# First full raw-Bass kernel for the two-layer pre-norm graph block: a five-engine software pipeline over sixteen groups of four graphs, with split float32r products

A Trainium2 kernel in raw Bass, reviewed for correctness before it was run.

## The reference

~~~python
import numpy as np
import jax
import jax.numpy as jnp
def _softmax(x, axis=-1):
    return jax.nn.softmax(x, axis=axis)
def _gelu(x):
    return jax.nn.gelu(x, approximate=True)
def _silu(x):
    return jax.nn.silu(x)
def _sigmoid(x):
    return jax.nn.sigmoid(x)
def _layernorm(x, axis=-1, eps=1e-05):
    m = jnp.mean(x, axis=axis, keepdims=True)
    v = jnp.var(x, axis=axis, keepdims=True)
    return (x - m) / jnp.sqrt(v + eps)
def _scatter_add(tgt, idx, src, axis=0):
    return tgt.at[idx].add(src)
def _segment_sum(src, seg, n):
    return jax.ops.segment_sum(src, seg, n)
kernel_name = 'mk_adj_preln_d2_adj_r2_f9196b'
def setup_inputs(seed: int=0):
    np.random.seed(seed)
    _w = jnp.asarray
    def _rec_inputs():
        import jax
        import jax.numpy as jnp
        _gk = jax.random.key(seed)
        x = 7.22e-05 + 1 * jax.random.normal(jax.random.fold_in(_gk, 1), (64, 128, 128), jnp.float32)
        _a = jax.random.bernoulli(jax.random.fold_in(_gk, 2), 0.03125, (64, 128, 128))
        _a = jnp.logical_or(_a, jnp.swapaxes(_a, -1, -2))
        _a = jnp.logical_or(_a, jnp.eye(128, dtype=bool))
        _af = _a.astype(jnp.float32)
        adj = _af
        return (x, adj)
    x, adj = _rec_inputs()
    def _L0_gnn_setup():
        import jax, jax.numpy as jnp
        import numpy as np
        from jax import lax
        DIM = 128
        EPS = 1e-05
        def _bn(h, g, b, m, v):
            scale = g / jnp.sqrt(v + EPS)
            return h * scale[None, :, None] + (b - m * scale)[None, :, None]
        def _conv1d(h, w, pad):
            return lax.conv_general_dilated(h, w, window_strides=(1,), padding=[(pad, pad)], dimension_numbers=('NCH', 'OIH', 'NCH'))
        key = jax.random.key(seed)
        ks = jax.random.split(key, 16)
        bs, n, d = (16, 1024, DIM)
        s = 0.05
        return {'x': jax.random.normal(ks[0], (bs, n, d), jnp.float32), 'mask': jnp.ones((bs, n, n), jnp.float32), 'w_se': jax.random.normal(ks[1], (3, d), jnp.float32) * s, 'b_se': jnp.zeros((3,), jnp.float32), 'conv1_w': jax.random.normal(ks[2], (d, d, 1), jnp.float32) * s, 'bn1_g': jnp.ones((d,), jnp.float32), 'bn1_b': jnp.zeros((d,), jnp.float32), 'bn1_m': jnp.zeros((d,), jnp.float32), 'bn1_v': jnp.ones((d,), jnp.float32), 'conv2_w': jax.random.normal(ks[3], (d, d, 17), jnp.float32) * s, 'bn2_g': jnp.ones((d,), jnp.float32), 'bn2_b': jnp.zeros((d,), jnp.float32), 'bn2_m': jnp.zeros((d,), jnp.float32), 'bn2_v': jnp.ones((d,), jnp.float32), 'w_msg': jax.random.normal(ks[4], (d, d), jnp.float32) * s, 'b_msg': jnp.zeros((d,), jnp.float32), 'w_ih': jax.random.normal(ks[5], (3 * d, 2 * d), jnp.float32) * s, 'b_ih': jnp.zeros((3 * d,), jnp.float32), 'w_hh': jax.random.normal(ks[6], (3 * d, d), jnp.float32) * s, 'b_hh': jnp.zeros((3 * d,), jnp.float32)}
    _L0_gnn_all = _L0_gnn_setup()
    _L0_gnn_in = {k: v for k, v in _L0_gnn_all.items() if k in ('w_se', 'b_se', 'conv1_w', 'bn1_g', 'bn1_b', 'bn1_m', 'bn1_v', 'conv2_w', 'bn2_g', 'bn2_b', 'bn2_m', 'bn2_v', 'w_msg', 'b_msg', 'w_ih', 'b_ih', 'w_hh', 'b_hh')}
    del _L0_gnn_all
    def _L1_gnn_setup():
        import jax, jax.numpy as jnp
        import numpy as np
        key = jax.random.key(seed)
        k1, k2, k3, k4 = jax.random.split(key, 4)
        B, N, F_in, F_out = (8, 1024, 128, 128)
        x = jax.random.normal(k1, (B, N, F_in), dtype=jnp.float32)
        adj = jax.random.uniform(k2, (B, N, N), dtype=jnp.float32)
        stdv = 1.0 / np.sqrt(F_out)
        weight = jax.random.uniform(k3, (F_in, F_out), dtype=jnp.float32, minval=-stdv, maxval=stdv)
        bias = jax.random.uniform(k4, (F_out,), dtype=jnp.float32, minval=-stdv, maxval=stdv)
        return {'x': x, 'adj': adj, 'weight': weight, 'bias': bias}
    _L1_gnn_all = _L1_gnn_setup()
    _L1_gnn_in = {k: v for k, v in _L1_gnn_all.items() if k in ('weight', 'bias')}
    del _L1_gnn_all
    return {'x': x, 'adj': adj, 'L0_gnn_w_se': _L0_gnn_in['w_se'], 'L0_gnn_b_se': _L0_gnn_in['b_se'], 'L0_gnn_conv1_w': _L0_gnn_in['conv1_w'], 'L0_gnn_bn1_g': _L0_gnn_in['bn1_g'], 'L0_gnn_bn1_b': _L0_gnn_in['bn1_b'], 'L0_gnn_bn1_m': _L0_gnn_in['bn1_m'], 'L0_gnn_bn1_v': _L0_gnn_in['bn1_v'], 'L0_gnn_conv2_w': _L0_gnn_in['conv2_w'], 'L0_gnn_bn2_g': _L0_gnn_in['bn2_g'], 'L0_gnn_bn2_b': _L0_gnn_in['bn2_b'], 'L0_gnn_bn2_m': _L0_gnn_in['bn2_m'], 'L0_gnn_bn2_v': _L0_gnn_in['bn2_v'], 'L0_gnn_w_msg': _L0_gnn_in['w_msg'], 'L0_gnn_b_msg': _L0_gnn_in['b_msg'], 'L0_gnn_w_ih': _L0_gnn_in['w_ih'], 'L0_gnn_b_ih': _L0_gnn_in['b_ih'], 'L0_gnn_w_hh': _L0_gnn_in['w_hh'], 'L0_gnn_b_hh': _L0_gnn_in['b_hh'], 'L1_gnn_weight': _L1_gnn_in['weight'], 'L1_gnn_bias': _L1_gnn_in['bias']}
def reference(x, adj, L0_gnn_w_se, L0_gnn_b_se, L0_gnn_conv1_w, L0_gnn_bn1_g, L0_gnn_bn1_b, L0_gnn_bn1_m, L0_gnn_bn1_v, L0_gnn_conv2_w, L0_gnn_bn2_g, L0_gnn_bn2_b, L0_gnn_bn2_m, L0_gnn_bn2_v, L0_gnn_w_msg, L0_gnn_b_msg, L0_gnn_w_ih, L0_gnn_b_ih, L0_gnn_w_hh, L0_gnn_b_hh, L1_gnn_weight, L1_gnn_bias):
    import jax
    import jax.numpy as jnp
    def _L0_gnn_ref(x, mask, w_se, b_se, conv1_w, bn1_g, bn1_b, bn1_m, bn1_v, conv2_w, bn2_g, bn2_b, bn2_m, bn2_v, w_msg, b_msg, w_ih, b_ih, w_hh, b_hh):
        import jax, jax.numpy as jnp
        import numpy as np
        from jax import lax
        DIM = 128
        EPS = 1e-05
        def _bn(h, g, b, m, v):
            scale = g / jnp.sqrt(v + EPS)
            return h * scale[None, :, None] + (b - m * scale)[None, :, None]
        def _conv1d(h, w, pad):
            return lax.conv_general_dilated(h, w, window_strides=(1,), padding=[(pad, pad)], dimension_numbers=('NCH', 'OIH', 'NCH'))
        d = x.shape[-1]
        xc = jnp.transpose(x, (0, 2, 1))
        h = _bn(_conv1d(xc, conv1_w, 0), bn1_g, bn1_b, bn1_m, bn1_v)
        h = jax.nn.relu(h)
        h = _bn(_conv1d(h, conv2_w, 8), bn2_g, bn2_b, bn2_m, bn2_v)
        x_conv = jnp.transpose(jax.nn.relu(h + xc), (0, 2, 1))
        s = x @ w_se.T + b_se
        sq = jnp.sum(s * s, axis=-1)
        dist = sq[:, :, None] + sq[:, None, :] - 2.0 * jnp.einsum('bnd,bmd->bnm', s, s)
        A = jnp.exp(-dist) * mask
        msg = jax.nn.relu(x @ w_msg.T + b_msg)
        x_nmp = jnp.einsum('bnm,bmd->bnd', A, msg)
        x_in = jnp.concatenate([x_conv, x_nmp], axis=-1)
        gi = x_in @ w_ih.T + b_ih
        gh = x @ w_hh.T + b_hh
        gi_r, gi_z, gi_n = (gi[..., :d], gi[..., d:2 * d], gi[..., 2 * d:])
        gh_r, gh_z, gh_n = (gh[..., :d], gh[..., d:2 * d], gh[..., 2 * d:])
        r = jax.nn.sigmoid(gi_r + gh_r)
        z = jax.nn.sigmoid(gi_z + gh_z)
        nn_ = jnp.tanh(gi_n + r * gh_n)
        return (1.0 - z) * nn_ + z * x
    def _L1_gnn_ref(x, adj, weight, bias):
        import jax, jax.numpy as jnp
        import numpy as np
        support = jnp.einsum('bni,io->bno', x, weight)
        out = jnp.einsum('bnm,bmo->bno', adj, support)
        return out + bias
    h = jnp.maximum(_layernorm(x, axis=-1), 0.0)
    x = x + _L0_gnn_ref(h, adj, L0_gnn_w_se, L0_gnn_b_se, L0_gnn_conv1_w, L0_gnn_bn1_g, L0_gnn_bn1_b, L0_gnn_bn1_m, L0_gnn_bn1_v, L0_gnn_conv2_w, L0_gnn_bn2_g, L0_gnn_bn2_b, L0_gnn_bn2_m, L0_gnn_bn2_v, L0_gnn_w_msg, L0_gnn_b_msg, L0_gnn_w_ih, L0_gnn_b_ih, L0_gnn_w_hh, L0_gnn_b_hh)
    h = jnp.maximum(_layernorm(x, axis=-1), 0.0)
    x = x + _L1_gnn_ref(h, adj, L1_gnn_weight, L1_gnn_bias)
    return x
_drawn_inputs = setup_inputs
def setup_inputs(seed=0):
    import zlib
    import numpy as np
    out = dict(_drawn_inputs(seed))
    spreads = {'L0_gnn_b_se': (0.0, 0.8),
     'L0_gnn_bn1_g': (1.0, 0.6),
     'L0_gnn_bn1_b': (0.0, 0.404),
     'L0_gnn_bn1_m': (0.0, 0.412),
     'L0_gnn_bn1_v': (1.0, 0.6),
     'L0_gnn_bn2_g': (1.0, 0.6),
     'L0_gnn_bn2_b': (0.0, 0.532),
     'L0_gnn_bn2_m': (0.0, 0.519),
     'L0_gnn_bn2_v': (1.0, 0.6),
     'L0_gnn_b_msg': (0.0, 0.1),
     'L0_gnn_b_ih': (0.0, 0.1),
     'L0_gnn_b_hh': (0.0, 0.323)}
    factors = {'L1_gnn_bias': 2.957}
    for name, (base, spread) in spreads.items():
        noise = np.random.default_rng([zlib.crc32(name.encode()), seed]).standard_normal(out[name].shape)
        drawn = base * np.exp(spread * noise) if base else spread * noise
        out[name] = jnp.asarray(drawn.astype(out[name].dtype))
    for name, factor in factors.items():
        out[name] = (out[name] * factor).astype(out[name].dtype)
    return out
~~~

## The kernel

A first version; none has passed the check yet.

The kernel keeps all 64 graphs' features and adjacency in SBUF and works in groups of four, so every tile is 512 columns wide. Each step normalises one group, runs conv1, the message path and distances for the next, conv2 and the gate products for a third, and the GRU tail and second layer for a fourth, with hand-placed semaphores between engines. The large products split each operand into a rounded float32r part and its remainder and sum three passes. Squared distances come from one nine-row matmul, and sigmoid is computed through tanh so that one activation table serves the kernel.

~~~python
import concourse.bass as bass
from concourse import mybir
from contextlib import ExitStack
F32 = mybir.dt.float32
F32R = mybir.dt.float32r
ALU = mybir.AluOpType
ACT = mybir.ActivationFunctionType
B, N, D = 64, 128, 128
GG = 4
W = GG * N
NG = B // GG
TAPS = 17
PAD = TAPS // 2
EPS = 1e-5
SE = 9
SE2 = 32
V_G1, V_B1, V_M1, V_V1, V_G2, V_B2, V_M2, V_V2, V_IR, V_IZ, V_IN, V_HR, V_HZ, V_HN, V_SX, V_ST, V_SA = range(17)
NV = 17
CHUNKS = ((0, 5), (5, 9), (9, 13), (13, 17))
def gnn_kernel(nc, x_in, adj_in, vec_in, early_in, conv_in, gate_in, late_in, out):
    ctx = ExitStack()
    with ctx:
        def sb(name, shape, dt=F32):
            return ctx.enter_context(nc.sbuf_tensor(name, shape, dt))
        def pb(name):
            return ctx.enter_context(nc.psum_tensor(name, [128, 512], F32))
        def sem(name):
            return ctx.enter_context(nc.semaphore(name))
        x_all = sb("x_all", [128, B * D])
        adj_all = sb("adj_all", [128, B * N])
        vec = sb("vec", [128, NV])
        early = sb("early", [128, 3 * D])
        early_hi = sb("early_hi", [128, 2 * D], F32R)
        early_lo = sb("early_lo", [128, 2 * D], F32R)
        conv = sb("conv", [128, TAPS * D])
        conv_hi = sb("conv_hi", [128, TAPS * D], F32R)
        conv_lo = sb("conv_lo", [128, TAPS * D], F32R)
        gate = conv[:, 0:9 * D]
        gate_hi = sb("gate_hi", [128, 9 * D], F32R)
        gate_lo = sb("gate_lo", [128, 9 * D], F32R)
        late = sb("late", [128, D + 2 * W])
        w_msg = early[:, 2 * D:3 * D]
        w_l1 = late[:, 0:D]
        msg_bias = late[:, D:D + W]
        l1_bias = late[:, D + W:D + 2 * W]
        neg_half = sb("neg_half", [128, GG])
        bn_var = sb("bn_var", [128, 2])
        bn_rs = sb("bn_rs", [128, 2])
        bn_a = sb("bn_a", [128, 2])
        bn_t = sb("bn_t", [128, 2])
        bn_b = sb("bn_b", [128, 2])
        rz_s = sb("rz_s", [128, 2])
        rz_b = sb("rz_b", [128, 2])
        hn_b = sb("hn_b", [128, 1])
        st1 = sb("st1", [128, GG, 6])
        mv1 = sb("mv1", [128, GG, 2])
        ve1 = sb("ve1", [128, GG])
        rs1 = sb("rs1", [128, GG])
        hn = sb("hn", [128, W])
        hT = [sb(f"hT{i}", [128, W]) for i in range(2)]
        hTb = [sb(f"hTb{i}", [128, W]) for i in range(2)]
        h_hi = [sb(f"h_hi{i}", [128, W], F32R) for i in range(2)]
        h_lo = [sb(f"h_lo{i}", [128, W], F32R) for i in range(2)]
        c1 = sb("c1", [128, GG, N])
        c1_hi = [sb(f"c1_hi{i}", [128, GG, N + 2 * PAD], F32R) for i in range(2)]
        c1_lo = [sb(f"c1_lo{i}", [128, GG, N + 2 * PAD], F32R) for i in range(2)]
        sx = sb("sx", [SE2 + SE, W])
        sy = sb("sy", [SE2 + SE, W])
        left = sb("left", [SE, W])
        right = sb("right", [SE, W])
        expd = sb("expd", [128, W])
        attT = sb("attT", [128, W])
        msg_t = sb("msg_t", [128, W])
        msg = sb("msg", [128, W])
        n_hi = [sb(f"n_hi{i}", [128, W], F32R) for i in range(2)]
        n_lo = [sb(f"n_lo{i}", [128, W], F32R) for i in range(2)]
        ct = sb("ct", [128, W])
        xc_hi = sb("xc_hi", [128, W], F32R)
        xc_lo = sb("xc_lo", [128, W], F32R)
        tr = sb("tr", [128, W])
        tz = sb("tz", [128, W])
        ghn = sb("ghn", [128, W])
        u = sb("u", [128, W])
        v = sb("v", [128, W])
        nn = sb("nn", [128, W])
        dif = sb("dif", [128, W])
        zw = sb("zw", [128, W])
        oT = sb("oT", [128, W])
        x1 = sb("x1", [128, W])
        x1b = sb("x1b", [128, W])
        st2 = sb("st2", [128, GG, 6])
        mv2 = sb("mv2", [128, GG, 2])
        ve2 = sb("ve2", [128, GG])
        rs2 = sb("rs2", [128, GG])
        hn2 = sb("hn2", [128, W])
        h2 = sb("h2", [128, W])
        uT = sb("uT", [128, W])
        ident = sb("ident", [128, 128])
        pF = pb("pF")
        pH = pb("pH")
        pC = pb("pC")
        pR, pZ, pI, pN = pb("pR"), pb("pZ"), pb("pI"), pb("pN")
        x_loaded = [sem(f"x_loaded{i}") for i in range(2)]
        adj_loaded = [sem(f"adj_loaded{i}") for i in range(2)]
        vec_loaded, early_loaded, conv_loaded, gate_loaded, late_loaded = map(
            sem, ("vec_loaded", "early_loaded", "conv_loaded", "gate_loaded", "late_loaded"))
        stored = sem("stored")
        half_set, var_set, bnrs_set, bna_set, bnt_set, bnb_set, rzs_set, vecs_set = map(
            sem, ("half_set", "var_set", "bnrs_set", "bna_set", "bnt_set", "bnb_set", "rzs_set", "vecs_set"))
        ident_zero, ident_set, pads_set = map(sem, ("ident_zero", "ident_set", "pads_set"))
        early_rounded, early_split, conv_rounded, conv_split, gate_rounded, gate_split = map(
            sem, ("early_rounded", "early_split", "conv_rounded", "conv_split", "gate_rounded", "gate_split"))
        st1_set, mv1_set, ve1_set, rs1_set, hn_set = map(sem, ("st1_set", "mv1_set", "ve1_set", "rs1_set", "hn_set"))
        hT_placed, hT_set, hhi_set, hlo_set, hTb_set = map(
            sem, ("hT_placed", "hT_set", "hhi_set", "hlo_set", "hTb_set"))
        conv1_done, c1_set, c1hi_set, c1lo_set = map(sem, ("conv1_done", "c1_set", "c1hi_set", "c1lo_set"))
        s_done, sy_set, lr_set = map(sem, ("s_done", "sy_set", "lr_set"))
        dist_done, exp_set, att_set = map(sem, ("dist_done", "exp_set", "att_set"))
        msg_done, msgt_set, msg_set = map(sem, ("msg_done", "msgt_set", "msg_set"))
        nmp_done, nhi_set, nlo_set = map(sem, ("nmp_done", "nhi_set", "nlo_set"))
        conv2_done, ct_set, xchi_set, xclo_set = map(sem, ("conv2_done", "ct_set", "xchi_set", "xclo_set"))
        gates_done = sem("gates_done")
        ghn_set, tz_set, u_set, v_set, nn_set, dif_set, zw_set, oT_set = map(
            sem, ("ghn_set", "tz_set", "u_set", "v_set", "nn_set", "dif_set", "zw_set", "oT_set"))
        o_placed, x1_set, st2_set, mv2_set, ve2_set, rs2_set, hn2_set, h2_set, x1b_set = map(
            sem, ("o_placed", "x1_set", "st2_set", "mv2_set", "ve2_set", "rs2_set", "hn2_set", "h2_set", "x1b_set"))
        uT_done, uT_set, l1_done, out_set = map(sem, ("uT_done", "uT_set", "l1_done", "out_set"))
        def have(eng, s, n):
            if not isinstance(n, int) or n > 0:
                eng.wait_ge(s, n)
        def steps(eng, step, first=-2):
            for t in range(first, 2):
                step(t, t // 2, t % 2)
            with eng.Fori(1, NG // 2 - 1) as u:
                step(2 * u, u, 0)
                step(2 * u + 1, u, 1)
            for t in range(NG - 2, NG + 1):
                step(t, t // 2, t % 2)
        def live(t, k=0):
            return not isinstance(t, int) or 0 <= t + k < NG
        def cols(g):
            return bass.ds(g * W, W)
        def graph(g, j):
            return bass.ds(g * W + j * N, N)
        def loaded(eng, pair, u, par, k):
            eng.wait_ge(pair[(par + k) % 2], 16 * (u + (par + k) // 2 + 1))
        block = ctx.enter_context(nc.Block())
        @block.sync
        def _(sp):
            sp.dma_start(x_all[:, 0:W], x_in[:, 0:W]).then_inc(x_loaded[0], 16)
            sp.dma_start(early[:], early_in).then_inc(early_loaded, 16)
            sp.dma_start(x_all[:, W:2 * W], x_in[:, W:2 * W]).then_inc(x_loaded[1], 16)
            sp.dma_start(conv[:], conv_in).then_inc(conv_loaded, 16)
            sp.wait_ge(conv_split, 1)
            sp.dma_start(gate, gate_in).then_inc(gate_loaded, 16)
            def load(t, u, par):
                loaded(sp, x_loaded, u, par, 2)
                sp.dma_start(x_all[:, cols(t + 4)], x_in[:, cols(t + 4)]).then_inc(x_loaded[par], 16)
                loaded(sp, adj_loaded, u, par, 2)
                sp.dma_start(adj_all[:, cols(t + 4)], adj_in[:, cols(t + 4)]).then_inc(adj_loaded[par], 16)
            def step(t, u, par):
                if live(t, 4) and not (isinstance(t, int) and t + 4 < 2):
                    load(t, u, par)
                if live(t, -1):
                    sp.wait_ge(out_set, t)
                    sp.dma_start(out[:, cols(t - 1)], x_all[:, cols(t - 1)]).then_inc(stored, 16)
            for t in range(-2, 2):
                step(t, t // 2, t % 2)
            with sp.Fori(1, NG // 2 - 2) as u:
                step(2 * u, u, 0)
                step(2 * u + 1, u, 1)
            for t in range(NG - 4, NG + 1):
                step(t, t // 2, t % 2)
            sp.wait_ge(stored, 16 * NG)
        @block.tensor
        def _(pe):
            def split_product(acc, w_hi, w_lo, m_hi, m_lo, start, stop):
                pe.matmul(acc, w_hi, m_hi, start=start, stop=False)
                pe.matmul(acc, w_hi, m_lo, start=False, stop=False)
                return pe.matmul(acc, w_lo, m_hi, start=False, stop=stop)
            def conv2_taps(par, lo, hi):
                for k in range(lo, hi):
                    last = split_product(pC[:], conv_hi[:, k * D:(k + 1) * D], conv_lo[:, k * D:(k + 1) * D],
                                         c1_hi[par][:, :, k:k + N], c1_lo[par][:, :, k:k + N],
                                         start=k == 0, stop=k == TAPS - 1)
                return last
            def gate_part(acc, part, which, m_hi, m_lo, start, stop):
                w = slice((3 * part + which) * D, (3 * part + which + 1) * D)
                return split_product(acc[:], gate_hi[:, w], gate_lo[:, w], m_hi[:], m_lo[:], start, stop)
            def step(t, u, par):
                a, g, d = t + 1, t, t - 1
                other = 1 - par
                if live(t, 1):
                    if isinstance(t, int) and t == -1:
                        pe.wait_ge(ident_set, 1)
                    have(pe, hn_set, a + 1)
                    have(pe, nlo_set, a)
                    for j in range(GG):
                        last = pe.transpose(pF[:, j * N:(j + 1) * N], hn[:, j * N:(j + 1) * N], ident[:])
                    last.then_inc(hT_placed, 1)
                if live(t):
                    if isinstance(t, int) and t == 0:
                        pe.wait_ge(conv_split, 1)
                        pe.wait_ge(pads_set, 1)
                    have(pe, c1lo_set, g + 1)
                    have(pe, ct_set, g)
                    conv2_taps(par, *CHUNKS[0])
                    conv2_taps(par, *CHUNKS[1])
                if live(t, 1):
                    if isinstance(t, int) and t == -1:
                        pe.wait_ge(early_split, 1)
                    have(pe, hlo_set, a + 1)
                    have(pe, out_set, a - 2)
                    split_product(pH[:], early_hi[:, 0:D], early_lo[:, 0:D], h_hi[other][:], h_lo[other][:],
                                  True, True).then_inc(conv1_done, 1)
                    split_product(pF[:], early_hi[:, D:2 * D], early_lo[:, D:2 * D], h_hi[other][:], h_lo[other][:],
                                  True, True).then_inc(s_done, 1)
                if live(t):
                    conv2_taps(par, *CHUNKS[2])
                if live(t, -1):
                    have(pe, oT_set, d + 1)
                    if live(t, 1):
                        have(pe, c1_set, a + 1)
                    for j in range(GG):
                        last = pe.transpose(pH[:, j * N:(j + 1) * N], oT[:, j * N:(j + 1) * N], ident[:])
                    last.then_inc(o_placed, 1)
                if live(t, 1):
                    have(pe, sy_set, a + 1)
                    for j in range(GG):
                        last = pe.matmul(pF[:, j * N:(j + 1) * N], hT[other][:, j * N:(j + 1) * N], w_msg,
                                         start=True, stop=True)
                    last.then_inc(msg_done, 1)
                if live(t):
                    conv2_taps(par, *CHUNKS[3]).then_inc(conv2_done, 1)
                if live(t, 1):
                    have(pe, lr_set, a + 1)
                    have(pe, msgt_set, a + 1)
                    for j in range(GG):
                        last = pe.matmul(pF[:, j * N:(j + 1) * N], left[:, j * N:(j + 1) * N],
                                         right[:, j * N:(j + 1) * N], start=True, stop=True)
                    last.then_inc(dist_done, 1)
                if live(t):
                    if isinstance(t, int) and t == 0:
                        pe.wait_ge(gate_split, 1)
                    have(pe, v_set, g)
                    have(pe, tz_set, g)
                    gate_part(pN, 2, 2, h_hi[par], h_lo[par], True, True)
                    gate_part(pR, 2, 0, h_hi[par], h_lo[par], True, False)
                    gate_part(pZ, 2, 1, h_hi[par], h_lo[par], True, False)
                    have(pe, nlo_set, g + 1)
                    gate_part(pR, 1, 0, n_hi[par], n_lo[par], False, False)
                    gate_part(pZ, 1, 1, n_hi[par], n_lo[par], False, False)
                    gate_part(pI, 1, 2, n_hi[par], n_lo[par], True, False)
                if live(t, -1):
                    have(pe, h2_set, d + 1)
                    for j in range(GG):
                        last = pe.matmul(pH[:, j * N:(j + 1) * N], h2[:, j * N:(j + 1) * N],
                                         adj_all[:, graph(d, j)], start=True, stop=True)
                    last.then_inc(uT_done, 1)
                if live(t):
                    have(pe, xclo_set, g + 1)
                    gate_part(pR, 0, 0, xc_hi, xc_lo, False, True)
                    gate_part(pZ, 0, 1, xc_hi, xc_lo, False, True)
                    gate_part(pI, 0, 2, xc_hi, xc_lo, False, True).then_inc(gates_done, 1)
                if live(t, 1):
                    have(pe, att_set, a + 1)
                    have(pe, msg_set, a + 1)
                    for j in range(GG):
                        last = pe.matmul(pF[:, j * N:(j + 1) * N], msg[:, j * N:(j + 1) * N],
                                         attT[:, j * N:(j + 1) * N], start=True, stop=True)
                    last.then_inc(nmp_done, 1)
                if live(t, -1):
                    have(pe, uT_set, d + 1)
                    if isinstance(t, int) and t == 1:
                        pe.wait_ge(late_loaded, 16)
                    for j in range(GG):
                        last = pe.matmul(pH[:, j * N:(j + 1) * N], uT[:, j * N:(j + 1) * N], w_l1,
                                         start=True, stop=True)
                    last.then_inc(l1_done, 1)
            steps(pe, step)
        @block.scalar
        def _(act):
            act.dma_start(vec[:], vec_in).then_inc(vec_loaded, 16)
            act.dma_start(adj_all[:, 0:W], adj_in[:, 0:W]).then_inc(adj_loaded[0], 16)
            act.dma_start(adj_all[:, W:2 * W], adj_in[:, W:2 * W]).then_inc(adj_loaded[1], 16)
            act.dma_start(late[:], late_in).then_inc(late_loaded, 16)
            act.wait_ge(vecs_set, 1)
            def step(t, u, par):
                a, g, d = t + 1, t, t - 1
                other = 1 - par
                if live(t, -1):
                    have(act, gates_done, d + 1)
                    act.activation(tr[:], pR[:], ACT.Tanh, bias=rz_b[:, 0:1], scale=0.5)
                    act.activation(ghn[:], pN[:], ACT.Identity, bias=hn_b[:, 0:1], scale=0.5).then_inc(ghn_set, 1)
                    have(act, oT_set, d)
                    act.activation(tz[:], pZ[:], ACT.Tanh, bias=rz_b[:, 1:2], scale=0.5).then_inc(tz_set, 1)
                    have(act, v_set, d + 1)
                    act.activation(nn[:], v[:], ACT.Tanh, bias=vec[:, V_IN:V_IN + 1], scale=1.0).then_inc(nn_set, 1)
                if live(t, 1):
                    have(act, hT_placed, a + 1)
                    have(act, dif_set, a - 1)
                    act.activation(hT[other][:], pF[:], ACT.Relu).then_inc(hT_set, 1)
                    have(act, conv1_done, a + 1)
                    have(act, c1lo_set, a)
                    act.activation(c1[:].rearrange("p g n -> p (g n)"), pH[:], ACT.Relu, bias=bn_b[:, 0:1],
                                   scale=bn_a[:, 0:1]).then_inc(c1_set, 1)
                    have(act, s_done, a + 1)
                    have(act, lr_set, a)
                    act.activation(sx[:], pF[0:SE2 + SE, :], ACT.Identity, bias=vec[0:SE2 + SE, V_SX:V_SX + 1],
                                   scale=1.0)
                    act.activation(sy[:], pF[0:SE2 + SE, :], ACT.Identity, bias=vec[0:SE2 + SE, V_ST:V_ST + 1],
                                   scale=vec[0:SE2 + SE, V_SA:V_SA + 1]).then_inc(sy_set, 1)
                if live(t, -1):
                    have(act, hn2_set, d + 1)
                    have(act, uT_done, d)
                    act.activation(h2[:], hn2[:], ACT.Relu).then_inc(h2_set, 1)
                if live(t, 1):
                    have(act, dist_done, a + 1)
                    have(act, att_set, a)
                    act.activation(expd[:], pF[:], ACT.Exp, scale=-1.0).then_inc(exp_set, 1)
                if live(t, -1):
                    have(act, uT_done, d + 1)
                    have(act, l1_done, d)
                    act.activation(uT[:], pH[:], ACT.Copy).then_inc(uT_set, 1)
                if live(t, 1):
                    have(act, nmp_done, a + 1)
                    act.activation(n_hi[other][:], pF[:], ACT.Copy).then_inc(nhi_set, 1)
            steps(act, step)
        @block.vector
        def _(dve):
            dve.memset(neg_half[:], -0.5).then_inc(half_set, 1)
            dve.wait_ge(vec_loaded, 16)
            dve.tensor_scalar(bn_var[:, 0:1], vec[:, V_V1:V_V1 + 1], EPS, None, ALU.add)
            dve.tensor_scalar(bn_var[:, 1:2], vec[:, V_V2:V_V2 + 1], EPS, None, ALU.add).then_inc(var_set, 1)
            dve.tensor_tensor(rz_s[:], vec[:, V_IR:V_IZ + 1], vec[:, V_HR:V_HZ + 1], ALU.add).then_inc(rzs_set, 1)
            dve.wait_ge(bnrs_set, 1)
            dve.tensor_tensor(bn_a[:, 0:1], bn_rs[:, 0:1], vec[:, V_G1:V_G1 + 1], ALU.mult)
            dve.tensor_tensor(bn_a[:, 1:2], bn_rs[:, 1:2], vec[:, V_G2:V_G2 + 1], ALU.mult).then_inc(bna_set, 1)
            dve.wait_ge(bna_set, 1)
            dve.tensor_tensor(bn_t[:, 0:1], bn_a[:, 0:1], vec[:, V_M1:V_M1 + 1], ALU.mult)
            dve.tensor_tensor(bn_t[:, 1:2], bn_a[:, 1:2], vec[:, V_M2:V_M2 + 1], ALU.mult).then_inc(bnt_set, 1)
            dve.wait_ge(bnt_set, 1)
            dve.tensor_tensor(bn_b[:, 0:1], vec[:, V_B1:V_B1 + 1], bn_t[:, 0:1], ALU.subtract)
            dve.tensor_tensor(bn_b[:, 1:2], vec[:, V_B2:V_B2 + 1], bn_t[:, 1:2], ALU.subtract)
            dve.wait_ge(rzs_set, 1)
            dve.tensor_scalar(rz_b[:], rz_s[:], 0.5, None, ALU.mult)
            dve.tensor_scalar(hn_b[:], vec[:, V_HN:V_HN + 1], 0.5, None, ALU.mult).then_inc(vecs_set, 1)
            for buf in (*c1_hi, *c1_lo):
                dve.memset(buf[:, :, 0:PAD].bitcast(F32), 0.0)
                last = dve.memset(buf[:, :, PAD + N:2 * PAD + N].bitcast(F32), 0.0)
            last.then_inc(pads_set, 1)
            def split(whole, hi, lo, rounded, done):
                dve.tensor_copy(hi, whole).then_inc(rounded, 1)
                dve.wait_ge(rounded, 1)
                dve.tensor_tensor(lo, whole, hi.bitcast(F32), ALU.subtract).then_inc(done, 1)
            def normalise1(t, u, par):
                b = t + 2
                loaded(dve, x_loaded, u, par, 2)
                for j in range(GG):
                    last = dve.bn_stats(st1[:, j, :], x_all[:, graph(b, j)])
                last.then_inc(st1_set, 1)
                have(dve, st1_set, b + 1)
                for j in range(GG):
                    last = dve.bn_aggr(mv1[:, j, :], st1[:, j, :])
                last.then_inc(mv1_set, 1)
                have(dve, mv1_set, b + 1)
                dve.tensor_scalar(ve1[:], mv1[:, :, 1], EPS, None, ALU.add).then_inc(ve1_set, 1)
            def apply1(t):
                b = t + 2
                have(dve, rs1_set, b + 1)
                have(dve, hT_placed, b)
                for j in range(GG):
                    last = dve.tensor_scalar(hn[:, j * N:(j + 1) * N], x_all[:, graph(b, j)], mv1[:, j, 0:1],
                                             rs1[:, j:j + 1], ALU.subtract, ALU.mult)
                last.then_inc(hn_set, 1)
            def step(t, u, par):
                a, g, d = t + 1, t, t - 1
                other = 1 - par
                if live(t, -1):
                    have(dve, ghn_set, d + 1)
                    dve.scalar_tensor_tensor(u_[:], tr[:], 1.0, ghn[:], ALU.add, ALU.mult).then_inc(u_set, 1)
                    have(dve, u_set, d + 1)
                    dve.tensor_tensor(v[:], pI[:], u_[:], ALU.add).then_inc(v_set, 1)
                    have(dve, dif_set, d + 1)
                    dve.scalar_tensor_tensor(zw[:], tz[:], 1.0, dif[:], ALU.add, ALU.mult).then_inc(zw_set, 1)
                    have(dve, zw_set, d + 1)
                    have(dve, o_placed, d)
                    dve.scalar_tensor_tensor(oT[:], zw[:], 0.5, nn[:], ALU.mult, ALU.add).then_inc(oT_set, 1)
                if live(t, 2):
                    normalise1(t, u, par)
                if isinstance(t, int) and t == -2:
                    apply1(t)
                    dve.wait_ge(early_loaded, 16)
                    split(early[:, 0:2 * D], early_hi[:], early_lo[:], early_rounded, early_split)
                if live(t, 1):
                    have(dve, sy_set, a + 1)
                    have(dve, dist_done, a)
                    dve.tensor_tensor(left[:], sx[0:SE, :], sy[0:SE, :], ALU.mult)
                    dve.tensor_tensor(right[:], sx[SE2:SE2 + SE, :], sy[SE2:SE2 + SE, :], ALU.mult).then_inc(lr_set, 1)
                if live(t, 2) and not (isinstance(t, int) and t == -2):
                    apply1(t)
                if isinstance(t, int) and t == -1:
                    dve.wait_ge(conv_loaded, 16)
                    split(conv[:], conv_hi[:], conv_lo[:], conv_rounded, conv_split)
                if live(t, -1):
                    have(dve, o_placed, d + 1)
                    have(dve, x1b_set, d)
                    dve.tensor_tensor(x1[:], pH[:], x_all[:, cols(d)], ALU.add).then_inc(x1_set, 1)
                    have(dve, x1_set, d + 1)
                    for j in range(GG):
                        last = dve.bn_stats(st2[:, j, :], x1[:, j * N:(j + 1) * N])
                    last.then_inc(st2_set, 1)
                    have(dve, st2_set, d + 1)
                    for j in range(GG):
                        last = dve.bn_aggr(mv2[:, j, :], st2[:, j, :])
                    last.then_inc(mv2_set, 1)
                    have(dve, mv2_set, d + 1)
                    dve.tensor_scalar(ve2[:], mv2[:, :, 1], EPS, None, ALU.add).then_inc(ve2_set, 1)
                if live(t, 1):
                    if isinstance(t, int) and t == -1:
                        dve.wait_ge(late_loaded, 16)
                    have(dve, msg_done, a + 1)
                    have(dve, msg_set, a)
                    dve.tensor_tensor(msg_t[:], pF[:], msg_bias, ALU.add).then_inc(msgt_set, 1)
                if live(t, -1):
                    have(dve, rs2_set, d + 1)
                    have(dve, h2_set, d)
                    for j in range(GG):
                        last = dve.tensor_scalar(hn2[:, j * N:(j + 1) * N], x1[:, j * N:(j + 1) * N],
                                                 mv2[:, j, 0:1], rs2[:, j:j + 1], ALU.subtract, ALU.mult)
                    last.then_inc(hn2_set, 1)
                if live(t):
                    have(dve, conv2_done, g + 1)
                    have(dve, hTb_set, g + 1)
                    dve.scalar_tensor_tensor(ct[:], pC[:], bn_a[:, 1:2], hTb[par][:], ALU.mult, ALU.add)\
                       .then_inc(ct_set, 1)
                    have(dve, ct_set, g + 1)
                    have(dve, gates_done, g)
                    dve.tensor_scalar(xc_hi[:], ct[:], 0.0, None, ALU.max).then_inc(xchi_set, 1)
                    have(dve, xchi_set, g + 1)
                    dve.scalar_tensor_tensor(xc_lo[:], ct[:], 0.0, xc_hi[:].bitcast(F32), ALU.max, ALU.subtract)\
                       .then_inc(xclo_set, 1)
                if live(t, 1):
                    loaded(dve, adj_loaded, u, par, 1)
                    have(dve, exp_set, a + 1)
                    have(dve, nmp_done, a)
                    dve.tensor_tensor(attT[:], expd[:], adj_all[:, cols(a)], ALU.mult).then_inc(att_set, 1)
                if isinstance(t, int) and t == -1:
                    dve.wait_ge(gate_loaded, 16)
                    split(gate, gate_hi[:], gate_lo[:], gate_rounded, gate_split)
                if live(t, 1):
                    have(dve, nhi_set, a + 1)
                    dve.tensor_tensor(n_lo[other][:], pF[:], n_hi[other][:].bitcast(F32), ALU.subtract)\
                       .then_inc(nlo_set, 1)
                if live(t, -1):
                    have(dve, l1_done, d + 1)
                    have(dve, x1b_set, d + 1)
                    dve.tensor_tensor(x_all[:, cols(d)], pH[:], x1b[:], ALU.add).then_inc(out_set, 1)
            u_ = u
            steps(dve, step)
        @block.gpsimd
        def _(pool):
            pool.memset(ident[:], 0.0).then_inc(ident_zero, 1)
            pool.wait_ge(ident_zero, 1)
            pool.affine_select(out=ident[:], in_=ident[:], compare_op=ALU.not_equal, fill=1.0, base=0,
                               pattern=[[-1, 128]], channel_multiplier=1).then_inc(ident_set, 1)
            pool.wait_ge(half_set, 1)
            pool.wait_ge(var_set, 1)
            pool.tensor_tensor(bn_rs[:], bn_var[:], neg_half[:, 0:2], ALU.pow).then_inc(bnrs_set, 1)
            pool.wait_ge(vecs_set, 1)
            def step(t, u, par):
                a, d = t + 1, t - 1
                other = 1 - par
                if live(t, -1):
                    have(pool, nn_set, d + 1)
                    have(pool, zw_set, d)
                    pool.tensor_tensor(dif[:], hT[other][:], nn[:], ALU.subtract).then_inc(dif_set, 1)
                if live(t, 2) and isinstance(t, int) and t == -2:
                    have(pool, ve1_set, t + 3)
                    pool.tensor_tensor(rs1[:], ve1[:], neg_half[:], ALU.pow).then_inc(rs1_set, 1)
                if live(t, 1):
                    have(pool, hT_set, a + 1)
                    pool.tensor_scalar(h_hi[other][:], hT[other][:], 1.0, 0.0, ALU.mult, ALU.add).then_inc(hhi_set, 1)
                    have(pool, hhi_set, a + 1)
                    pool.tensor_tensor(h_lo[other][:], hT[other][:], h_hi[other][:].bitcast(F32), ALU.subtract)\
                        .then_inc(hlo_set, 1)
                if live(t, 2) and not (isinstance(t, int) and t == -2):
                    have(pool, ve1_set, t + 3)
                    have(pool, hn_set, t + 2)
                    pool.tensor_tensor(rs1[:], ve1[:], neg_half[:], ALU.pow).then_inc(rs1_set, 1)
                if live(t, 1):
                    have(pool, c1_set, a + 1)
                    have(pool, conv2_done, a - 1)
                    pool.tensor_scalar(c1_hi[other][:, :, PAD:PAD + N], c1[:], 1.0, 0.0, ALU.mult, ALU.add)\
                        .then_inc(c1hi_set, 1)
                    have(pool, c1hi_set, a + 1)
                    pool.tensor_tensor(c1_lo[other][:, :, PAD:PAD + N], c1[:],
                                       c1_hi[other][:, :, PAD:PAD + N].bitcast(F32), ALU.subtract)\
                        .then_inc(c1lo_set, 1)
                    have(pool, ct_set, a - 1)
                    pool.tensor_scalar(hTb[other][:], hT[other][:], bn_b[:, 1:2], 1.0, ALU.add, ALU.mult)\
                        .then_inc(hTb_set, 1)
                if live(t, -1):
                    have(pool, ve2_set, d + 1)
                    pool.tensor_tensor(rs2[:], ve2[:], neg_half[:], ALU.pow).then_inc(rs2_set, 1)
                if live(t, 1):
                    have(pool, msgt_set, a + 1)
                    have(pool, nmp_done, a)
                    pool.tensor_scalar(msg[:], msg_t[:], 0.0, 0.0, ALU.max, ALU.add).then_inc(msg_set, 1)
                if live(t, -1):
                    if isinstance(t, int) and t == 1:
                        pool.wait_ge(late_loaded, 16)
                    have(pool, out_set, d)
                    pool.tensor_tensor(x1b[:], x1[:], l1_bias, ALU.add).then_inc(x1b_set, 1)
            steps(pool, step)
def kernel(**inputs):
    import numpy as np
    import concourse.bacc as bacc
    from concourse.bass_utils import run_bass_kernel_spmd
    p = {k: np.asarray(v) for k, v in inputs.items()}
    f = {k.removeprefix("L0_gnn_"): v for k, v in p.items()}
    one, zero = np.ones(3, np.float32), np.zeros(3, np.float32)
    gap = np.zeros(SE2 - SE, np.float32)
    tail = np.zeros(128 - SE2 - SE, np.float32)
    b_se, w_se = f["b_se"], f["w_se"].T
    zw = np.zeros((D, 3), np.float32)
    se_x = np.concatenate([b_se, b_se, one, gap, b_se, one, b_se, tail])
    se_t = np.concatenate([one, b_se, one, gap, -2 * one, one, b_se, tail])
    se_a = np.concatenate([zero, one, zero, gap, zero, zero, one, tail])
    w_s = np.concatenate([w_se, w_se, zw, np.zeros((D, SE2 - SE), np.float32), w_se, zw, w_se,
                          np.zeros((D, 128 - SE2 - SE), np.float32)], axis=1)
    vec = np.stack([f["bn1_g"], f["bn1_b"], f["bn1_m"], f["bn1_v"], f["bn2_g"], f["bn2_b"], f["bn2_m"], f["bn2_v"],
                    *f["b_ih"].reshape(3, D), *f["b_hh"].reshape(3, D), se_x, se_t, se_a], axis=1)
    rows = lambda b: np.broadcast_to(np.tile(b, GG), (128, W))
    arrays = {
        "x_in": p["x"].transpose(1, 0, 2).reshape(N, B * D),
        "adj_in": p["adj"].transpose(2, 0, 1).reshape(N, B * N),
        "vec_in": vec,
        "early_in": np.concatenate([f["conv1_w"][:, :, 0].T, w_s, f["w_msg"].T], axis=1),
        "conv_in": f["conv2_w"].transpose(1, 2, 0).reshape(D, TAPS * D),
        "gate_in": np.concatenate([f["w_ih"][:, 0:D].T, f["w_ih"][:, D:2 * D].T, f["w_hh"].T], axis=1),
        "late_in": np.concatenate([p["L1_gnn_weight"], rows(f["b_msg"]), rows(p["L1_gnn_bias"])], axis=1),
    }
    arrays = {k: np.ascontiguousarray(a) for k, a in arrays.items()}
    nc = bacc.Bacc("TRN2", target_bir_lowering=False, num_devices=1)
    args = [nc.dram_tensor(k, a.shape, F32, kind="ExternalInput").ap() for k, a in arrays.items()]
    out = nc.dram_tensor("out", (N, B * D), F32, kind="ExternalOutput").ap()
    gnn_kernel(nc, *args, out)
    r = run_bass_kernel_spmd(nc, [arrays], core_ids=[0])
    return r.results[0]["out"].reshape(N, B, D).transpose(1, 0, 2)
~~~

## The check

The check is the build for the chip, then a run in the instruction-level simulator with its race detector on. The run must end, and the outputs must be finite and agree with the reference within bounds. The ways it can end:

A. it passes
B. a data race: two accesses to the same memory (SBUF, PSUM or DRAM) that nothing orders, a PSUM bank conflict among them
C. a semaphore race: a wait that different increments can meet, or an increment or clear that is not ordered with a wait and can change what the wait sees
D. deadlock or hang: instructions wait on each other for ever, whether the build finds the cycle, the simulator stops, or the run times out
E. NaN or inf turns up in an output or on the way
F. wrong values: finite, but they differ from the reference by more than the check allows
G. a read of memory that was never written or still holds another tile's data, or an access out of bounds
H. the build refuses the kernel: no space, an operand or instruction that the hardware rules do not allow, or a check of the builder such as low-precision accumulation
I. the chip stops the program with an error

## The review, before the run

**PSUM, seven full banks.**
- `pF` holds five results per step, and each overwrite waits for the last reader.
  - The transposes wait for `nlo_set`.
  - The s product waits for `hlo_set`, which follows ACT's `hT`.
  - The message product waits for `sy_set`.
  - The distances wait for `msgt_set`.
  - The nmp product waits for `att_set`, which follows `expd`.
- `pH` holds conv1, the oT transposes, uT and l1.
  - The waits are `out_set >= a - 2`, `c1_set`, `h2_set` (after x1) and `uT_set`.
  - At t=15 and t=16 conv1 is gone and its `out_set` wait with it. `oT_set` still covers the bank, because DVE issues oT(d) after the previous group's out.
- `pC` waits for `ct_set >= g`. `pR`, `pN` and `pI` are covered by `v_set >= g`, and `pZ` by `tz_set >= g`.
- Open accumulation groups sit in different banks, so no start flag clears another group's bits (the Trainium skill, "PSUM — Partial Sum Buffer").

**Double buffers.**
- `hT[other]` is rewritten after `dif_set >= a - 1`, which is exactly group a-2. PE's older reads come before `hT_placed`.
- `h_hi/h_lo` are rewritten after `hT_set`, which follows PE's previous step.
- `c1_hi/c1_lo` wait for `conv2_done >= a - 1`, and `hTb` for `ct_set >= a - 1`.
- `n_hi/n_lo` follow `nmp_done`, which comes after the gates that read the old pair.

**Single buffers.**
- `c1`, `sx/sy`, `left/right`, `expd`, `attT`, `msg_t`, `msg`, `xc_*`, `dif`, `oT`, `x1`, `x1b`, `hn2`, `h2` and `uT` each have a back-wait with the right index.
- `tr`, `ghn`, `v` and `rs2` have no direct one, but earlier waits order them.
- Same-engine read-after-write pairs on DVE and Pool all wait, as in `have(dve, ct_set, g + 1)`.

**DMA counts.**
- `loaded` gives 16 at t=-2 and t=-1. SP waits for group t+2 before it issues t+4 on the same semaphore, so no two loads share one in flight.
- SP's loop covers t=2..11 and the tail starts at 12, so the last load is group 15.
- `stored` reaches 16·16 = 256, and only the total is awaited.
- The gate load over `conv` waits for `conv_split`.
- Pads are zeroed before `early_split`, hence before conv1 and Pool's first c1 write. PE also waits for `pads_set`.

**Deadlock.** The startup needs only groups 0 and 1 before `conv_split`, so SP's wait there closes no cycle. In the steady step, DVE's u, v, then ACT's nn, Pool's dif, DVE's zw and oT follow the engines' program orders. So do x1, rs2, hn2, h2, uT and l1. The loop trips (t=2..13, then 14..16) match on the four compute engines.

**Layout and algebra.**
- Left rows are [s, s², 1] and right rows [-2s, 1, s²], giving the distance. It is symmetric, so `adj.transpose(2,0,1)` fits both attention and `uT`.
- Tap k reads padded columns k..k+127, which is pad 8.
- `vec` has 17 columns in the order of the constants, and `se_*` and `w_s` add up to 128.
- nn + 0.5(tz+1)(h-nn) is the GRU output.

**Numerics.** The split drops only lo·lo. Variance is the population one with eps added before the power. Tanh and exp share a table set (the Trainium skill, "ScalarE: Activation LUTs").

**Space.** SBUF use is about 199,100 bytes per partition against roughly 212,990 usable (the Trainium skill, "SBUF — State Buffer").

**Least trust.** The builder's view of float32r operands deserves the least trust. Pads are zeroed through `.bitcast(F32)` but read as F32R, and conv2 takes a `[128, 4, 128]` moving view against the flat `pC[:]`. Pool's `ALU.pow` and `bn_aggr` on a two-dimensional slice also depend on operand rules. All look legal in size and alignment, and float32r outputs are always 128 rows, but no code line proves acceptance.

Chances: A 0.62, B 0.09, C 0.02, D 0.04, E 0.02, F 0.06, G 0.02, H 0.12, I 0.01.

Forecast: A.

## The result

The version passed the check.

## Why

The check passed, so the build, the race detector and the comparison all accepted this version. No earlier try and no run with a part left out is shown. What follows is read from the code, and every slip described is not run.

**PSUM banks.** Each bank tensor is 512 fp32 columns, which is one whole 2 KiB bank, so seven of the eight are used. The 51 matmuls into `pC` are interleaved with start-flagged matmuls into `pF` and `pH`. Those are other banks, so the partial sums survive. The four start-flagged matmuls of each per-graph result in `pF` or `pH` each write their own columns and nothing accumulates on them afterwards.

**Reuse inside a step.**
- The transposes of `oT` overwrite conv1 in `pH`. `have(pe, c1_set, a + 1)` holds them until ScalarE has read it, and no other wait on that path does. Without it, TensorE could write the bank ScalarE is reading.
- The distances overwrite the messages in `pF`. `have(pe, msgt_set, a + 1)` is needed because `lr_set` comes from an earlier VectorE instruction.
- `have(pe, out_set, a - 2)` looks just as vital but is a duplicate. conv1 already waits for `hlo_set`. Pool makes that after `dif` of group d, which needs `v` of d, and `v` follows the output of d-1 on VectorE.

**`hT`.** Groups d and a share a parity. ScalarE's new `hT` waits with `have(act, dif_set, a - 1)`, and a-1 equals d+1, so `dif` of d has been read out. With `a - 2` the wait would cover only d-1, and ScalarE could overwrite the tile under Pool.

**Order of instructions.** On VectorE, `apply1` comes before `ve2` and `msg_t`, and it waits for `rs1_set`. On Pool, `rs1` comes before `rs2` and `msg`, which wait for `ve2_set` and `msgt_set`. Had `rs1` stood after either of them, Pool would wait for VectorE while VectorE waited for Pool.

**Start-up.** On SP, the loads of groups 0 and 1 precede `sp.wait_ge(conv_split, 1)`. On VectorE, `normalise1` of group 1 precedes the split of `conv`. If the load of group 1 came after SP's wait, VectorE would wait for SP and SP for VectorE. Without the wait, the load into `gate` could overwrite taps still being split.

**Counts.** SP's loop covers t=2..11 and its tail 12..16. The other loops cover 2..13 with a tail of 14..16. Before loading group t+4, SP waits for group t+2 on the same semaphore, so a partial increment cannot pass for a full one. `stored` ends at 256.

**Values.** `left` is [s, s², 1] and `right` is [-2s, 1, s²]. `adj_in` puts the summed node on partitions, which both products need. `u_ = u` keeps the tile reachable where `u` names the trip.

The pass does not show which waits are needed, how wide the numeric margin is, or which instruction forms the build accepts outside these shapes.

## On a chip

The activation page that the review names gives the table generator a budget of 400 ULP for `exp`, and nothing shown says whether the simulator follows the chip's tables for `Exp` and `Tanh`. Nothing shown compares the simulator with the chip on float32r rounding or on Pool's `ALU.pow`, so the error margin and the speed on a chip stay open.

## The review in hindsight

The forecast was right. What decided it was going through the reuse of `pF` and `pH` one result after another, naming the wait that follows the last reader, and then checking t=15 and t=16, where conv1 and its wait drop out. The index of `dif_set >= a - 1` was worked out to the exact group, which is where a mistake of one would hide.

One step was loose. The review wrote that the distance "is symmetric, so `adj.transpose(2,0,1)` fits both attention and `uT`". The product for `uT` does not use the distance. It fits because `adj_all` holds adj[b, n, m] at partition m, so the contraction runs over m. The symmetry is needed only for `expd`. The conclusion was correct.

The deadlock paragraph listed the chain through the GRU tail but did not work out the place of Pool's `rs1` before `rs2` and `msg`, on which that freedom also rests. The doubts about float32r operands, `ALU.pow` and `bn_aggr` were fairly given as the place of least trust, since no printed line could close them. The build's acceptance did.

## What to carry to other kernels

In a hand-synchronised pipeline that passes one PSUM bank through several results per step, list the results in program order and name, for each overwrite, the wait that follows the last reader. Repeat this for the first and last trips, where some stages and their waits vanish. For double buffers, turn each wait's count into a group number. For deadlock, compare the order of paired instructions on both engines, because a wait that is right can still close a cycle when its producer stands too late.
